# A change to a kernel

A Trainium2 kernel in raw Bass. Each change is traced through the code before it is run; then its result is given, and at the end why.

## The inputs

The reference program's inputs, by name, type and shape:

~~~text
L0_attn_x: float32 [8, 512, 128]
L0_attn_Wq: float32 [128, 128]
L0_attn_bq: float32 [128]
L0_attn_Wk: float32 [128, 128]
L0_attn_bk: float32 [128]
L0_attn_Wv: float32 [128, 128]
L0_attn_bv: float32 [128]
L0_attn_Wl: float32 [128, 128]
L0_attn_bl: float32 [128]
L0_attn_Wo: float32 [128, 128]
L0_attn_bo: float32 [128]
L0_ffn_w_router: float32 [128, 8]
L0_ffn_w1: float32 [8, 128, 512]
L0_ffn_b1: float32 [8, 512]
L0_ffn_w2: float32 [8, 512, 128]
L0_ffn_b2: float32 [8, 128]
L1_attn_W_in: float32 [128, 512]
L1_attn_W_conv: float32 [256, 1, 3]
L1_attn_W_xproj: float32 [256, 96]
L1_attn_W_dt: float32 [64, 256]
L1_attn_b_dt: float32 [256]
L1_attn_W_out: float32 [256, 128]
L1_attn_ln_g: float32 [256]
L1_attn_ln_b: float32 [256]
L1_ffn_router_w: float32 [128, 16]
L1_ffn_gate_w: float32 [16, 128, 64]
L1_ffn_up_w: float32 [16, 128, 64]
L1_ffn_down_w: float32 [16, 64, 128]
L1_ffn_shared_gate_w: float32 [128, 128]
L1_ffn_shared_up_w: float32 [128, 128]
L1_ffn_shared_down_w: float32 [128, 128]
~~~

## The kernel

This version passes the check below. Parts that the changes do not touch are left out, as marked.

~~~python
from contextlib import ExitStack
import concourse.bass as bass
from concourse import mybir
ALU = mybir.AluOpType
ACT = mybir.ActivationFunctionType
F32 = mybir.dt.float32
F32R = mybir.dt.float32r
BF16 = mybir.dt.bfloat16
AX_X = mybir.AxisListType.X
P = 128
B, T, E = 8, 512, 128
TILES = T // P
# ... lines 13 to 16 left out
H, HD = 16, 8
HG = 4
DI, DS, DTR = 256, 16, 64
DC = DI // P
# ... lines 21 to 24 left out
V_BDT, V_G, V_B = 44, 46, 48
NVEC = 50
N_ROWS, N_WEIGHTS = 9, 19
PHASES = ("moe0", "attn", "moe0", "moe1", "ssm", "moe1")
class Chain:
    def __init__(self, eng, sem, per):
        self.eng, self.sem, self.per, self.k, self.base = eng, sem, per, 0, 0
    def begin(self, n):
        self.base, self.k = n * self.per, 0
    def __call__(self, ins):
        self.k += 1
        ins.then_inc(self.sem, 1)
        self.eng.wait_ge(self.sem, self.base + self.k)
    def end(self):
        assert self.k == self.per, (self.k, self.per)
def build(nc, a, out, phases=PHASES):
    nc.disable_value_cache = True
    with ExitStack() as ctx:
# ... lines 43 to 46 left out
        bank = [ctx.enter_context(nc.psum_tensor(f"bank{i}", [P, 512], F32)) for i in range(8)]
# ... lines 48 to 60 left out
        vecs = sb("vecs", [P, NVEC])
# ... lines 62 to 91 left out
        def view(rows, cols, dt=F32, until=None):
            mem["count"] += 1
            return (until or mem[mem["now"]]).enter_context(nc.sbuf_tensor(f"shared{mem['count']}", [rows, cols], dt))[:, :]
# ... lines 95 to 106 left out
        def need(eng, semaphore, value):
            if not isinstance(value, int) or value > 0:
                eng.wait_ge(semaphore, value)
        def prior(b):
            return b - 1 if isinstance(b, int) else (b * (B - 3) + 1) // (B - 2)
        def flat(v):
            return v.rearrange("p a b -> p (a b)")
        def rsqrt(var_sem, k, done):
            nc.gpsimd.nop(nofuse=True)
            nc.gpsimd.tensor_scalar(var[:], mv[:, :, 1], EPS, None, ALU.add).then_inc(var_sem, 1)
            nc.gpsimd.wait_ge(var_sem, k + 1)
            nc.gpsimd.tensor_tensor(rs_y[:], var[:], neg_half[:], ALU.pow).then_inc(done, 1)
        def norm_a(v, f, b):
            chain = Chain(v, ln_chain, LN_STEPS)
# ... lines 121 to 130 left out
            nc.vector.nop(nofuse=True)
# ... lines 132 to 138 left out
        def norm_c(v, f, b):
# ... lines 140 to 142 left out
            for i in range(TILES):
                last = nc.vector.tensor_scalar(xn[:, i, :], x[:, i, :], mv[:, i, 0:1], rs_y[:, i:i + 1], ALU.subtract, ALU.mult)
# ... lines 145 to 151 left out
        def norm_act(f, par):
            nc.scalar.wait_ge(xnT_ps, f + 1)
            nc.scalar.copy(xnT[par][:], bank[7][:]).then_inc(xnT_ready, 1)
        def after_phases(eng, n):
            if n:
                eng.wait_ge(x_upd, B * n)
        def sequences(eng, body, c0=0):
            body(c0, 0, True, False)
            with eng.Fori(0, (B - 2) // 2) as i:
# ... lines 161 to 165 left out
        def load_weights(q):
# ... lines 167 to 181 left out
            for dst, src in weights:
                q.dma_start(dst, src).then_inc(w_loaded, 16)
            assert len(weights) == N_WEIGHTS
        moe_sems = {}
        def moe_phase(n, kind):
# ... lines 187 to 193 left out
            if kind not in moe_sems:
                moe_sems[kind] = {k: sem(f"moe{kind}_{k}") for k in names}
# ... lines 196 to 202 left out
            tmp = [view(P, T) for _ in range(2)]
            acc = [view(P, T) for _ in range(2)]
            xh, xl = ([view(P, T, F32R) for _ in range(2)] for _ in range(2))
            if kind == 0:
                RING = 2 * HC
                with ExitStack() as gone:
                    hid = [view(P, T, F32, gone) for _ in range(RING)]
                hl = [view(P, T, F32R) for _ in range(RING)]
                hh = [view(P, T, F32R) for _ in range(RING)]
                wh, wl_ = (view(P, NE0 * 2 * HID, F32R).rearrange("p (e k h) -> p e k h", e=NE0, k=2) for _ in range(2))
            else:
                hid = [view(P, T) for _ in range(5)]
                silu = [view(P, T) for _ in range(2)]
                gh, gl = (view(P, 2 * IT * P, F32R).rearrange("p (k j m) -> p k j m", k=2, j=IT) for _ in range(2))
# ... lines 217 to 237 left out
            def coef_act(b):
                nc.scalar.wait_ge(s["ct_ps"], b + 1)
                need(nc.scalar, s["row_loaded"], 16 * ROW_DMAS * b)
                nc.scalar.copy(coefT[0:ne, :], bank[6][0:ne, :]).then_inc(s["ct_sb"], 1)
            z, q, r, sel, th = (m[:, :, 0:ne] for m in (lg, rt_a, rt_b, rt_c, rt_th))
            def router_a(v, b):
                chain = Chain(v, s["rt_chain"], RT_STEPS)
# ... lines 245 to 249 left out
                nc.vector.tensor_tensor(z, ps, wide(rt_m), ALU.subtract).then_inc(s["z_ready"], 1)
# ... lines 251 to 255 left out
            def router_b(chain):
                chain(nc.vector.scalar_tensor_tensor(out=r, in0=sel, scalar=-BIG, in1=z, op0=ALU.mult, op1=ALU.add))
# ... lines 258 to 262 left out
                chain(nc.vector.tensor_tensor(sel, q, sel, ALU.add))
            def router_c(v, b, chain):
                v.wait_ge(s["th_ready"], b + 1)
                chain(nc.vector.tensor_scalar(r, th, -1.0, 1.0, ALU.mult, ALU.add))
                chain(nc.vector.reciprocal(r, r))
                chain(nc.vector.scalar_tensor_tensor(out=r, in0=th, scalar=1.0, in1=r, op0=ALU.add, op1=ALU.mult))
                chain(nc.vector.tensor_reduce(rt_n[:], r, AX_X, ALU.add))
# ... lines 270 to 284 left out
            def pool1(b, par, first_, last_):
# ... lines 286 to 288 left out
                for e in range(PAIRS):
                    need(nc.gpsimd, s["hid_ready"], PAIRS * (b - 1) + e + 1)
                    nc.gpsimd.nop(nofuse=True)
                    nc.gpsimd.partition_broadcast(coefB[:, e, :], row[0:1, 8 + e, :]).then_inc(s["bc_half"], 1)
                    nc.gpsimd.wait_ge(s["bc_half"], PAIRS * b + e + 1)
                    nc.gpsimd.nop(nofuse=True)
# ... lines 295 to 304 left out
            def back_dve(v, b):
                v.wait_ge(s["back_ready"], b + 1)
                nc.vector.tensor_tensor(flat(x_of(b % B)), bank[6][:], flat(x_of(b % B)), ALU.add).then_inc(x_upd, 1)
# ... lines 308 to 312 left out
            def xh_act(b, par):
                nc.scalar.wait_ge(xnT_ready, f0 + b + 1)
                nc.scalar.copy(xh[par][:], xnT[par][:]).then_inc(s["xh_ready"], 1)
            def xl_dve(v, b, par):
                v.wait_ge(s["xh_ready"], b + 1)
                nc.vector.tensor_tensor(xl[par][:], xnT[par][:], xh[par][:], ALU.subtract).then_inc(s["xl_ready"], 1)
# ... lines 319 to 325 left out
            def w_hi_act(e):
                nc.scalar.wait_ge(w_staged[e % 2], 32 * (occ * NE0 // 2 + e // 2 + 1))
                nc.scalar.copy(wh[:, e, :, :], staged[e % 2][:]).then_inc(s["w_hi"], 1)
            def w_lo_dve(v, e):
                v.wait_ge(s["w_hi"], NE0 * occ + e + 1)
                nc.vector.tensor_tensor(wl_[:, e, :, :], staged[e % 2][:], wh[:, e, :, :], ALU.subtract).then_inc(s["w_lo"], 1)
# ... lines 332 to 348 left out
            def gelu0(b, k):
# ... lines 350 to 352 left out
                nc.scalar.activation(hid[k % RING][:], bank[k % 4][:], ACT.Gelu_apprx_tanh,
                                     bias=vecs[:, V_B1 + k:V_B1 + k + 1]).then_inc(s["act_done"], 1)
            def hh_act(b, k):
                e, c = k // HC, k % HC
                nc.scalar.wait_ge(s["act_done"], CH * b + k + 1)
                nc.scalar.copy(hh[k % RING][:], hid[k % RING][:]).then_inc(s["hh_ready"], 1)
            def hl_dve(v, b, k):
# ... lines 360 to 366 left out
                nc.vector.tensor_tensor(hl[k % RING][:], hid[k % RING][:], hh[k % RING][:], ALU.subtract).then_inc(s["hl_ready"], 1)
            def combine0(v, b, par, e):
# ... lines 369 to 373 left out
                nc.vector.scalar_tensor_tensor(out=into[:], in0=bank[4 + e % 2][:], scalar=vecs[:, V_B2 + e:V_B2 + e + 1],
                                               in1=coefB[:, e, :], op0=ALU.add, op1=ALU.mult).then_inc(s["y_used"], 1)
            def mix_pool(b, par, e):
# ... lines 377 to 379 left out
                nc.gpsimd.tensor_tensor(acc[par][:], tmp[e % 2][:], acc[par][:], ALU.add).then_inc(s["mixed"], 1)
# ... lines 381 to 434 left out
            def pool0(b, par, first_, last_):
                nc.gpsimd.wait_ge(s["row_loaded"], 16 * (b + 1))
                for e in range(NE0):
                    need(nc.gpsimd, s["y_used"], NE0 * (b - 1) + e + 1)
                    nc.gpsimd.nop(nofuse=True)
# ... lines 440 to 455 left out
            def g_hi_act():
                for k, (j0, j1) in enumerate(SPLITS):
                    nc.scalar.copy(gh[:, :, j0:j1, :], gate_up[:, :, j0:j1, :]).then_inc(s["w_hi"], 1)
            def g_lo_dve(v, k):
                j0, j1 = SPLITS[k]
                v.wait_ge(s["w_hi"], 2 * occ + k + 1)
                nc.vector.tensor_tensor(gl[:, :, j0:j1, :], gate_up[:, :, j0:j1, :], gh[:, :, j0:j1, :],
                                        ALU.subtract).then_inc(s["w_lo"], 1)
# ... lines 464 to 472 left out
            def down1(b, par, j):
                if j == 0:
                    nc.tensor.wait_ge(s["gated"], IT * b + 1)
                    need(nc.tensor, s["acc_ready"], b - 1 if c0 else prior(b))
# ... lines 477 to 577 left out
                else:
                    c.wait_ge(w_loaded, 16 * N_WEIGHTS)
                    g_hi_act()
                router_act(c0)
                coef_act(c0)
                sequences(c, act0 if kind == 0 else act1, c0)
            def vector(v):
                after_phases(v, n)
                xl_dve(v, c0, 0)
                if kind == 0:
                    w_lo_dve(v, 0)
                    w_lo_dve(v, 1)
                else:
                    g_lo_dve(v, 0)
                    g_lo_dve(v, 1)
                router_dve(v, c0)
                sequences(v, lambda b, par, f, l: (dve0 if kind == 0 else dve1)(v, b, par, f, l), c0)
                if kind == 0:
                    combine0(v, c0 + B - 1, 1, NE0 - 2)
                    combine0(v, c0 + B - 1, 1, NE0 - 1)
                else:
                    weigh1(v, c0 + B - 1, 1, IT - 1)
                    sum1(v, c0 + B - 1, 1)
                back_dve(v, c0 + B - 1)
            def gpsimd(g):
                after_phases(g, n)
                sequences(g, pool0 if kind == 0 else pool1, c0)
                if kind == 0:
                    mix_pool(c0 + B - 1, 1, NE0 - 2)
                    mix_pool(c0 + B - 1, 1, NE0 - 1)
            def sync(q):
                if kind == 0:
                    load0(0)
                    load0(1)
                    if n == 0:
                        load_x_rest(q)
                after_phases(q, n)
                sequences(q, sync0 if kind == 0 else row_sp, c0)
            return {"tensor": tensor, "scalar": scalar, "vector": vector, "gpsimd": gpsimd, "sync": sync}
# ... lines 617 to 623 stand in the diff
            saved = {c: sem(f"p{n}_{c}_saved") for c in "qk"}
            ld = [[sem(f"p{n}_qk_loaded{i}{g}") for g in range(H // HG)] for i in range(2)]
            m_ld = [[sem(f"p{n}_m_loaded{i}{g}") for g in range(H // HG)] for i in range(2)]
            new_phase()
            qa = [view(P, H * T, BF16).rearrange("p (h t) -> p h t", h=H) for _ in range(2)]
            ka = [view(P, H * T, BF16).rearrange("p (h t) -> p h t", h=H) for _ in range(2)]
            v_all = view(P, B * TILES * H * (HD + 1)).rearrange("p (n h d) -> p n h d", h=H, d=HD + 1)
            v9 = [view(P, TILES * H * (HD + 1)).rearrange("p (n h d) -> p n h d", h=H, d=HD + 1) for _ in range(2)]
            new_part()
            q_sb, kk_sb, vv_sb, k_sb = (view(P, T) for _ in range(4))
            rest = {"q": view(P, T), "k": view(P, T)}
            parts = {c: [view(P, 3 * T, BF16).rearrange("p (j t) -> p j t", j=3) for _ in range(2)] for c in "qk"}
            new_part()
            probs = [view(P, HG * T).rearrange("p (h t) -> p h t", h=HG) for _ in range(2)]
            o_sb = view(P, T)
            o_tok = view(P, T).rearrange("p (i e) -> p i e", i=TILES)
            ot_sb = view(P, T)
            xbo = view(P, T)
            mneg = view(P, TILES * H).rearrange("p (i h) -> p i h", i=TILES)
            mrest = view(P, TILES * HG).rearrange("p (i h) -> p i h", i=TILES)
            mparts = view(P, TILES * 3 * HG, BF16).rearrange("p (i j h) -> p i j h", i=TILES, j=3)
            rec = view(P, TILES * HG).rearrange("p (i h) -> p i h", i=TILES)
            mT = [[view(3 * HG, T, BF16) for _ in range(H // HG)] for _ in range(2)]
            zero3, ones3 = view(3, T, BF16), view(3, T, BF16)
            scratch = {c: nc.dram_tensor(f"p{n}_{c}_parts", (B, 3, P, T), BF16, kind="Internal").ap() for c in "qk"}
            scale = float(HD) ** -0.5
            STEPS = (H // HG) * TILES
            def pe_a(b, par, first_, last_):
                x = xnT[par][:]
                nc.tensor.wait_ge(xnT_ready, f0 + b + 1)
                for i, (w, ps, sb_) in enumerate(((wq_p[:], "q_ps", "q_sb"), (wk[:], "kk_ps", "kk_sb"), (wv[:], "vv_ps", "vv_sb"))):
                    need(nc.tensor, s[sb_], b)
                    nc.tensor.matmul(bank[i][:], w, x, start=True, stop=True).then_inc(s[ps], 1)
                nc.tensor.wait_ge(s["kk_sb"], b + 1)
                need(nc.tensor, s["k_sb"], b)
                nc.tensor.matmul(bank[3][:], wl_p[:], kk_sb[:], start=True, stop=True).then_inc(s["k_ps"], 1)
                nc.tensor.wait_ge(s["vv_sb"], b + 1)
                need(nc.tensor, s["v_sb"], b)
                for i in range(TILES):
                    last = nc.tensor.matmul(bank[4][:, i * P:(i + 1) * P], vv_sb[:, i * P:(i + 1) * P], wl[:], start=True, stop=True)
                last.then_inc(s["v_ps"], 1)
                if not last_:
                    norm_pe(f0 + b + 1)
            def act_a(b, par, first_, last_):
                def biased(i, ps, dst, at, done, free, count):
                    nc.scalar.wait_ge(s[ps], b + 1)
                    need(nc.scalar, s[free], count)
                    nc.scalar.activation(dst[:], bank[i][:], ACT.Identity, bias=vecs[:, at:at + 1]).then_inc(s[done], 1)
                biased(1, "kk_ps", kk_sb, V_BK, "kk_sb", "k_ps", b)
# ... lines 673 to 693 stand in the diff
                    norm_c(v, f0 + b + 1, b + 1)
                v.wait_ge(s["v_ps"], b + 1)
                nc.vector.tensor_tensor(
                    v_all[:, bass.ds(b * TILES, TILES), :, 0:HD], bank[4][:].rearrange("p (i h d) -> p i h d", i=TILES, d=HD),
# ... lines 698 to 709 stand in the diff
                    nc.sync.dma_start(scratch[c][bass.ds(b, 1)].rearrange("o j p t -> p (o j) t"), parts[c][par][:]).then_inc(saved[c], 16)
            NLD = 7
            M0, M1 = 6 * HD, 6 * HD + 3
            GB = H // HG
            def load(b, par, g):
                q, k = (scratch[c][bass.ds(b, 1)].rearrange("o j (d h) t -> (o j d) h t", h=H)[:, g * HG:(g + 1) * HG, :] for c in "qk")
                hs = slice(g * HG, (g + 1) * HG)
                for r, j, w in ((0, 0, 3), (3, 1, 2), (5, 2, 1)):
                    src = q[j * HD:(j + 1) * HD].unsqueeze(0).to_broadcast([w, HD, HG, T])
                    nc.sync.dma_start(qa[par][r * HD:(r + w) * HD, hs, :], src).then_inc(ld[par][g], 16)
                for r, j, w in ((0, 0, 3), (3, 0, 2), (5, 0, 1)):
                    nc.sync.dma_start(ka[par][r * HD:(r + w) * HD, hs, :], k[j * HD:(j + w) * HD]).then_inc(ld[par][g], 16)
                nc.sync.dma_start(qa[par][M0:M1, hs, :], zero3.unsqueeze(1).to_broadcast([3, HG, T])).then_inc(ld[par][g], 16)
            def max_pe(b, par, t):
                h, i = t // TILES, t % TILES
                if t % (HG * TILES) == 0:
                    nc.tensor.wait_ge(ld[par][h // HG], 16 * NLD * (b // 2 + 1))
                need(nc.tensor, s["mx_read"], H * TILES * b + t - 1)
                nc.tensor.matmul(bank[t % 2][:], qa[par][:, h, i * P:(i + 1) * P], ka[par][:, h, :], start=True, stop=True).then_inc(s["mx_ready"], 1)
            def max_dve(v, b, t):
                h, i = t // TILES, t % TILES
                v.wait_ge(s["mx_ready"], H * TILES * b + t + 1)
                nc.vector.tensor_reduce(mneg[:, i, h:h + 1], bank[t % 2][:], AX_X, ALU.max, negate=True).then_inc(s["mx_read"], 1)
            def msplit_dve(v, b, g):
                chain = Chain(v, s["m_chain"], 3)
                chain.begin(b * (H // HG) + g)
                v.wait_ge(s["mx_read"], H * TILES * b + HG * TILES * (g + 1))
                need(v, s["mT_ps"], b * (H // HG) + g)
                m = mneg[:, :, g * HG:(g + 1) * HG]
                chain(nc.vector.tensor_copy(mparts[:, :, 0, :], m))
                chain(nc.vector.tensor_tensor(mrest[:], m, mparts[:, :, 0, :], ALU.subtract))
                chain(nc.vector.tensor_copy(mparts[:, :, 1, :], mrest[:]))
                chain.end()
                nc.vector.tensor_tensor(mparts[:, :, 2, :], mrest[:], mparts[:, :, 1, :], ALU.subtract).then_inc(s["m_split"], 1)
            def mT_pe(b, g):
                nc.tensor.wait_ge(s["m_split"], b * GB + g + 1)
                for i in range(TILES):
                    last = nc.tensor.transpose(bank[7][:].bitcast(BF16)[0:3 * HG, i * P:(i + 1) * P],
                                               mparts[:, i, :, :].rearrange("p j h -> p (j h)"), identb[:])
                last.then_inc(s["mT_ps"], 1)
            def mT_act(b, par, g):
                nc.scalar.wait_ge(s["mT_ps"], b * GB + g + 1)
                nc.scalar.copy(mT[par][g][:], bank[7][:].bitcast(BF16)[0:3 * HG, 0:T]).then_inc(s["mT_sb"], 1)
# ... lines 753 to 769 left out
            def av_pe(b, par, st):
                g, kt = st // TILES, st % TILES
                nc.tensor.wait_ge(s["exp_done"], H * TILES * b + HG * (st + 1))
                if st == 0:
                    nc.tensor.wait_ge(s["v9_ready"], b + 1)
# ... lines 775 to 780 left out
            def o_act(b, g):
                nc.scalar.wait_ge(s["av_done"], STEPS * b + TILES * (g + 1))
                need(nc.scalar, s["oT_ps"], GB * b + g)
                nc.scalar.copy(o_sb[:], bank[6][:]).then_inc(s["o_sb"], 1)
# ... lines 785 to 805 left out
            def ot_act(b):
                nc.scalar.wait_ge(s["otT_ps"], b + 1)
                nc.scalar.copy(ot_sb[:], bank[7][:]).then_inc(s["ot_sb"], 1)
# ... lines 809 to 813 left out
            def xbo_pool(b):
                need(nc.gpsimd, x_upd, f0 + b)
                nc.gpsimd.tensor_tensor(xbo[:], flat(x_of(b)), flat(bo_bc[:]), ALU.add).then_inc(s["x_bo"], 1)
            def z_dve(v, b):
                v.wait_ge(s["z_ready"], b + 1)
                v.wait_ge(s["x_bo"], b + 1)
                nc.vector.tensor_tensor(flat(x_of(b)), bank[7][:], xbo[:], ALU.add).then_inc(x_upd, 1)
# ... lines 821 to 899 left out
            def pool_b(b, par, first_, last_):
                need(nc.gpsimd, s["av_done"], STEPS * prior(b))
                nc.gpsimd.nop(nofuse=True)
                nc.gpsimd.tensor_copy(v9[par][:].rearrange("p n h d -> p (n h d)"),
                                      v_all[:, bass.ds(b * TILES, TILES), :, :].rearrange("p n h d -> p (n h d)")).then_inc(s["v9_ready"], 1)
                xbo_pool(b)
            def tensor(t):
# ... lines 907 to 910 left out
                nc.tensor.wait_ge(s["k_sb"], B)
                nc.tensor.wait_ge(s["q_sb"], B)
                nc.tensor.wait_ge(s["vv_sb"], B)
                nc.tensor.wait_ge(s["v_sb"], B)
                nc.tensor.wait_ge(s["zeroed"], 6)
                nc.tensor.wait_ge(s["qk_ones"], 32)
# ... lines 917 to 931 left out
            def scalar(c):
                after_phases(c, n)
                sequences(c, act_a)
                nc.scalar.wait_ge(s["q_split"], B)
                nc.scalar.wait_ge(s["k_split"], B)
                nc.scalar.wait_ge(s["v_ps"], B)
                for c_ in "qk":
                    nc.scalar.wait_ge(saved[c_], 16 * B)
# ... lines 940 to 945 left out
            def vector(v):
                after_phases(v, n)
                v.wait_ge(tables_ready, 2)
                for m in (qa[0], ka[0]):
                    nc.vector.memset(m[:], 0.0).then_inc(s["zeroed"], 1)
                nc.vector.memset(bank[6][:], 0.0).then_inc(s["zeroed"], 1)
                nc.vector.memset(v_all[:, :, :, HD:], 1.0).then_inc(s["zeroed"], 1)
                sequences(v, lambda b, par, f, l: dve_a(v, b, par, f, l))
                for c_ in "qk":
                    v.wait_ge(saved[c_], 16 * B)
                v.wait_ge(s["v_ps"], B)
                v.wait_ge(s["k_split"], B)
                nc.vector.memset(zero3, 0.0).then_inc(s["m_consts"], 1)
                nc.vector.memset(ones3, 1.0).then_inc(s["m_consts"], 1)
# ... lines 960 to 964 left out
                o_dve(v, B - 1, GB - 1)
                z_dve(v, B - 1)
                norm_a(v, f0 + B, 0)
                norm_c(v, f0 + B, 0)
            def gpsimd(g):
                g.wait_ge(w_loaded, 16 * N_WEIGHTS)
                g.partition_broadcast(bl_bc[:], bl_bc[0:1, :])
                for i in range(TILES):
                    last = g.partition_broadcast(bo_bc[:, TILES - 1 - i, :], bo_bc[0:1, 0, :])
                for w, w_p in ((wq, wq_p), (wl, wl_p)):
                    last = g.tensor_copy(w_p[:].rearrange("p (d h) -> p d h", d=HD), w[:].rearrange("p (h d) -> p d h", d=HD))
                last.then_inc(tables_ready, 1)
                after_phases(g, n)
                for m in (qa[1], ka[1]):
                    nc.gpsimd.memset(m[:], 0.0).then_inc(s["zeroed"], 1)
                sequences(g, pool_a)
                nc.gpsimd.wait_ge(s["v_sb"], B)
                nc.gpsimd.wait_ge(s["q_split"], B)
                for c_ in "qk":
                    nc.gpsimd.wait_ge(saved[c_], 16 * B)
                sequences(g, pool_b)
                norm_b(f0 + B)
            def sync(q):
                after_phases(q, n)
                sequences(q, sp_a)
                for c_ in "qk":
                    q.wait_ge(saved[c_], 16 * B)
                q.wait_ge(s["zeroed"], 6)
                q.wait_ge(s["m_consts"], 2)
                for m in ka:
                    q.dma_start(m[M0:M1, :, :], ones3.unsqueeze(1).to_broadcast([3, H, T])).then_inc(s["qk_ones"], 16)
                for i in range(2):
                    for g in range(GB):
                        load(i, i, g)
                for g in range(GB - 1):
                    m_sp(0, 0, g)
                sequences(q, sp_b)
            return {"tensor": tensor, "scalar": scalar, "vector": vector, "gpsimd": gpsimd, "sync": sync}
# ... lines 1003 to 1009 stand in the diff
            z_all = view(P, DC * B * T).rearrange("p (c b t) -> p c b t", c=DC, b=B)
            dtlo_all = view(DTR, B * T).rearrange("p (b t) -> p b t", b=B)
            decays = view(1, B * T).rearrange("p (b t) -> p b t", b=B)
            c_all = view(P, B * TILES * DS).rearrange("p (n d) -> p n d", d=DS)
            bs_all = view(P, TILES * B).rearrange("p (i b) -> p i b", i=TILES)
            s_tok = view(P, B * TILES).rearrange("p (b i) -> p b i", b=B)
            decay8, state8 = view(B, T), view(B, T)
            new_part()
            xs_pad = [view(P, T + 2) for _ in range(DC)]
            conv = [view(P, T) for _ in range(DC)]
            xs = [[view(P, T) for _ in range(DC)] for _ in range(2)]
# ... lines 1021 to 1027 stand in the diff
            new_part()
            y = view(P, TILES * DS).rearrange("p (i d) -> p i d", i=TILES)
            yn = view(P, T)
            yg = [view(P, T) for _ in range(DC)]
            yz = [[view(P, T) for _ in range(DC)] for _ in range(2)]
            at_bc, n_bc = DTR, 2 * DS + 1
            def pe_1(b, par, first_, last_):
                nc.tensor.wait_ge(xnT_ready, f0 + b + 1)
                for c in range(DC):
                    need(nc.tensor, s["xs_sb"], DC * b)
                    nc.tensor.matmul(bank[c][:], w_in[:, c * P:(c + 1) * P], xnT[par][:], start=True, stop=True).then_inc(s["xs_ps"], 1)
                for c in range(DC):
                    need(nc.tensor, s["z_act"], DC * b)
                    nc.tensor.matmul(bank[2 + c][:], w_in[:, DI + c * P:DI + (c + 1) * P], xnT[par][:], start=True, stop=True).then_inc(s["xs_ps"], 1)
                if not first_:
                    x_proj(b - 1, 1 - par)
                if not last_:
                    norm_pe(f0 + b + 1)
            def x_proj(b, par):
                nc.tensor.wait_ge(s["xs_act"], DC * (b + 1))
                for c in range(DC):
                    last = nc.tensor.matmul(bank[4][0:DTR, :], w_x[:, c, 0:DTR], xs[par][c][:], start=(c == 0), stop=(c == DC - 1))
                last.then_inc(s["dtlo_ps"], 1)
                for i in range(TILES):
                    for c in range(DC):
                        last = nc.tensor.matmul(bank[5 + par][:, i * n_bc:(i + 1) * n_bc], xs[par][c][:, i * P:(i + 1) * P],
                                                w_x[:, c, at_bc:], start=(c == 0), stop=(c == DC - 1))
                last.then_inc(s["bc_ps"], 1)
            def xs_act(b, par):
                for c in range(DC):
                    nc.scalar.wait_ge(s["conv"], DC * b + c + 1)
                    nc.scalar.activation(xs[par][c][:], conv[c][:], ACT.Silu).then_inc(s["xs_act"], 1)
            def dtlo_act(b):
                nc.scalar.wait_ge(s["dtlo_ps"], b + 1)
                nc.scalar.copy(dtlo_all[:, bass.ds(b, 1), :], bank[4][0:DTR, :]).then_inc(s["dtlo_sb"], 1)
            def act_1(b, par, first_, last_):
                if not first_:
                    xs_act(b - 1, 1 - par)
                for c in range(DC):
                    nc.scalar.wait_ge(s["xs_ps"], 2 * DC * b + c + 1)
                    need(nc.scalar, s["conv"], DC * (b - 1) + c + 1)
                    nc.scalar.copy(xs_pad[c][:, 1:T + 1], bank[c][:]).then_inc(s["xs_sb"], 1)
# ... lines 1070 to 1076 left out
            def conv_dve(chain, v, b, c):
# ... lines 1078 to 1080 left out
                chain(nc.vector.tensor_scalar(conv[c][:], xs_pad[c][:, 1:T + 1], w[1], None, ALU.mult))
                chain(nc.vector.scalar_tensor_tensor(out=conv[c][:], in0=xs_pad[c][:, 0:T], scalar=w[0], in1=conv[c][:],
                                                     op0=ALU.mult, op1=ALU.add))
                nc.vector.scalar_tensor_tensor(out=conv[c][:], in0=xs_pad[c][:, 2:T + 2], scalar=w[2], in1=conv[c][:],
                                               op0=ALU.mult, op1=ALU.add).then_inc(s["conv"], 1)
            def bs_dve(v, b, par):
                chain = Chain(v, s["bs_chain"], 2)
                chain.begin(b)
                v.wait_ge(s["bc_ps"], b + 1)
                nc.vector.tensor_copy(bcx[:], bank[5 + par][:, 0:TILES * n_bc].rearrange("p (i n) -> p i n", i=TILES)).then_inc(s["bc_sb"], 1)
                v.wait_ge(s["bc_sb"], b + 1)
                chain(nc.vector.tensor_tensor(bx[:], bcx[:, :, 0:DS], bcx[:, :, 2 * DS:].to_broadcast([P, TILES, DS]), ALU.mult))
                chain(nc.vector.tensor_reduce(bs_all[:, :, bass.ds(b, 1)], bx[:], AX_X, ALU.add))
                chain.end()
                nc.vector.tensor_copy(c_all[:, bass.ds(b * TILES, TILES), :], bcx[:, :, DS:2 * DS]).then_inc(s["bs"], 1)
                v.wait_ge(s["bs"], b + 1)
            def dve_1(v, b, par, first_, last_):
                if not last_:
                    norm_a(v, f0 + b + 1, b + 1)
                chain = Chain(v, s["conv_chain"], 2 * DC)
                chain.begin(b)
                conv_dve(chain, v, b, 0)
                if not last_:
                    norm_c(v, f0 + b + 1, b + 1)
                for c in range(1, DC):
                    conv_dve(chain, v, b, c)
                chain.end()
                if not first_:
                    bs_dve(v, b - 1, 1 - par)
            def pe_2(b, par, first_, last_):
                for c in range(DC):
                    need(nc.tensor, s["e_sb"], prior(b))
                    last = nc.tensor.matmul(bank[2 * par + c][:], w_dt[:, c * P:(c + 1) * P],
                                            dtlo_all[:, bass.ds(b, 1), :].rearrange("p o t -> p (o t)"), start=True, stop=True)
                last.then_inc(s["dt_ps"], 1)
                if not first_:
                    mean_pe(b - 1, 1 - par)
            def mean_pe(b, par):
                nc.tensor.wait_ge(s["dsum"], b + 1)
# ... lines 1120 to 1134 stand in the diff
                nc.scalar.wait_ge(s["e_sb"], b + 1)
                need(nc.scalar, s["dsum"], b)
                nc.scalar.activation(ln_t[:], e_t[:], ACT.Ln, bias=1.0).then_inc(s["ln"], 1)
            def decay_act(b, par):
                nc.scalar.wait_ge(s["dm_ps"], b + 1)
                nc.scalar.activation(decays[0:1, bass.ds(b, 1), :], bank[4 + par][0:1, :], ACT.Exp, scale=-1.0).then_inc(s["decay"], 1)
# ... lines 1141 to 1150 stand in the diff
                nc.vector.tensor_tensor(d[:], d[:], ln_t[:, 1, :], ALU.add).then_inc(s["dsum"], 1)
            def dve_4a(v, b):
                chain = Chain(v, s["y_chain"], 2)
                chain.begin(b)
                chain(nc.vector.tensor_tensor(y[:], c_all[:, bass.ds(b * TILES, TILES), :],
                                              s_tok[:, bass.ds(b, 1), :].rearrange("p o i -> p (o i)").unsqueeze(2).to_broadcast([P, TILES, DS]),
                                              ALU.mult))
                for i in range(TILES):
                    last = nc.vector.bn_stats(stats[:, i, :], y[:, i, :])
                chain(last)
                nc.vector.nop(nofuse=True)
                for i in range(TILES):
# ... lines 1163 to 1168 stand in the diff
                    last = nc.vector.tensor_scalar(yn[:, i * P:(i + 1) * P].rearrange("p (r d) -> p r d", d=DS),
                                                   y[:, i, :].unsqueeze(1).to_broadcast([P, P // DS, DS]),
                                                   mv[:, i, 0:1], rs_y[:, i:i + 1], ALU.subtract, ALU.mult)
                last.then_inc(s["yn"], 1)
                v.wait_ge(s["yn"], b + 1)
            def dve_4b(v, b, par):
                for c in range(DC):
                    v.wait_ge(s["yg"], DC * b + c + 1)
                    need(v, s["z_ready"], prior(b))
                    nc.vector.tensor_tensor(yz[par][c][:], yg[c][:], z_all[:, c, bass.ds(b, 1), :].rearrange("p o t -> p (o t)"),
                                            ALU.mult).then_inc(s["yz"], 1)
            def dve_4c(v, b, par):
                v.wait_ge(s["z_ready"], b + 1)
                nc.vector.tensor_tensor(flat(x_of(b)), bank[2 + par][:], flat(x_of(b)), ALU.add).then_inc(x_upd, 1)
            def dve_4(v, b, par, first_, last_):
                if not last_:
                    dve_4a(v, b + 1)
# ... lines 1186 to 1191 stand in the diff
                for i in range(TILES):
                    last = nc.tensor.transpose(bank[par][:, i * P:(i + 1) * P], yn[:, i * P:(i + 1) * P], ident[:])
                last.then_inc(s["ynT_ps"], 1)
                if not first_:
                    z_pe4(b - 1, 1 - par)
            def z_pe4(b, par):
                nc.tensor.wait_ge(s["yz"], DC * (b + 1))
                need(nc.tensor, x_upd, f0 + b - 1)
                for i in range(TILES):
                    for c in range(DC):
                        last = nc.tensor.matmul(bank[2 + par][:, i * P:(i + 1) * P], yz[par][c][:, i * P:(i + 1) * P], w_out[:, c, :],
                                                start=(c == 0), stop=(c == DC - 1))
                last.then_inc(s["z_ready"], 1)
            def act_4(b, par, first_, last_):
                nc.scalar.wait_ge(s["ynT_ps"], b + 1)
                for c in range(DC):
                    need(nc.scalar, s["yz"], DC * (b - 1) + c + 1)
                    nc.scalar.activation(yg[c][:], bank[par][:], ACT.Identity, bias=vecs[:, V_B + c:V_B + c + 1],
                                         scale=vecs[:, V_G + c:V_G + c + 1]).then_inc(s["yg"], 1)
            def tensor(t):
                after_phases(t, n)
                t.wait_ge(w_loaded, 16 * N_WEIGHTS)
                sequences(t, pe_1)
                x_proj(B - 1, 1)
                nc.tensor.wait_ge(s["dtlo_sb"], B)
                nc.tensor.wait_ge(s["z_act"], DC * B)
                nc.tensor.wait_ge(s["bs"], B)
                sequences(t, pe_2)
                mean_pe(B - 1, 1)
                for i in range(TILES):
                    last = nc.tensor.transpose(bank[6][0:B, i * P:(i + 1) * P], bs_all[:, i, :], ident[:])
                last.then_inc(s["bs_ps"], 1)
                nc.tensor.wait_ge(s["scanned"], 1)
                for i in range(TILES):
                    last = nc.tensor.transpose(bank[6][:, i * B:(i + 1) * B], state8[:, i * P:(i + 1) * P], ident[0:B, 0:B])
                last.then_inc(s["s_ps"], 1)
                sequences(t, pe_4)
                z_pe4(B - 1, 1)
                norm_pe(f0 + B)
            def scalar(c):
                after_phases(c, n)
                nc.scalar.wait_ge(s["edges"], 2 * DC)
                sequences(c, act_1)
                xs_act(B - 1, 1)
                dtlo_act(B - 1)
                nc.scalar.wait_ge(s["bc_ps"], B)
                nc.scalar.wait_ge(s["bs"], B)
                sequences(c, act_2)
                decay_act(B - 1, 1)
                nc.scalar.wait_ge(s["dm_ps"], B)
                sequences(c, act_4)
                norm_act(f0 + B, 0)
            def vector(v):
                after_phases(v, n)
                v.wait_ge(w_loaded, 16 * N_WEIGHTS)
                for c in range(DC):
                    for e in (0, T + 1):
                        nc.vector.memset(xs_pad[c][:, e:e + 1], 0.0).then_inc(s["edges"], 1)
                v.wait_ge(s["edges"], 2 * DC)
                sequences(v, lambda b, par, f, l: dve_1(v, b, par, f, l))
                bs_dve(v, B - 1, 1)
                v.wait_ge(s["xs_act"], DC * B)
                v.wait_ge(s["bs"], B)
                v.wait_ge(s["bc_ps"], B)
                sequences(v, lambda b, par, f, l: dve_2(v, b, par, f, l))
                v.wait_ge(s["bs_ps"], 1)
                v.wait_ge(s["decay_rows"], 16)
                nc.vector.tensor_tensor_scan(state8[:], decay8[:], bank[6][0:B, :], 0.0, ALU.mult, ALU.add).then_inc(s["scanned"], 1)
                v.wait_ge(s["s_ps"], 1)
                nc.vector.tensor_copy(s_tok[:].rearrange("p b i -> p i b"),
                                      bank[6][:, 0:TILES * B].rearrange("p (i b) -> p i b", i=TILES)).then_inc(s["s_tok"], 1)
                v.wait_ge(s["s_tok"], 1)
# ... lines 1264 to 1269 stand in the diff
                norm_c(v, f0 + B, 0)
            def y_pool(b, par, first_, last_):
                nc.gpsimd.wait_ge(s["y_mv"], b + 1)
                rsqrt(s["y_var"], b, s["y_rs"])
            def gpsimd(g):
                after_phases(g, n)
                sequences(g, lambda b, par, f, l: None if l else norm_b(f0 + b + 1))
                sequences(g, y_pool)
                norm_b(f0 + B)
            def sync(q):
                q.wait_ge(s["decay"], B)
                q.dma_start(decay8[:], decays[0:1, :, :]).then_inc(s["decay_rows"], 16)
            return {"tensor": tensor, "scalar": scalar, "vector": vector, "gpsimd": gpsimd, "sync": sync}
        make = {"attn": attn_phase, "ssm": ssm_phase, "moe0": lambda n: moe_phase(n, 0), "moe1": lambda n: moe_phase(n, 1)}
        plan = [make[p](n) for n, p in enumerate(phases)]
        new_phase()
        block = ctx.enter_context(nc.Block())
        ov = out.rearrange("b (i p) e -> p (b i) e", p=P)
        r1 = lambda v: v.rearrange("(o n) -> o n", o=1)
        @block.sync
        def _(q):
            q.dma_start(x_res[:, 0:TILES, :], xv[:, 0:TILES, :]).then_inc(x_first, 16)
            q.dma_start(wr0[:], a["L0_ffn_w_router"]).then_inc(x_first, 16)
            rows = [
                (V_B1, a["L0_ffn_b1"].rearrange("e (c p) -> (e c) p", p=P)), (V_B2, a["L0_ffn_b2"]),
                (V_BK, r1(a["L0_attn_bk"])), (V_BV, r1(a["L0_attn_bv"])),
                (V_BDT, a["L1_attn_b_dt"].rearrange("(c p) -> c p", p=P)),
                (V_G, a["L1_attn_ln_g"].rearrange("(c p) -> c p", p=P)),
                (V_B, a["L1_attn_ln_b"].rearrange("(c p) -> c p", p=P))]
            for at, v in rows:
                q.dma_start(vec_rows[at:at + v.shape[0], :], v).then_inc(rows_loaded, 16)
            for at, v in ((V_BQ, a["L0_attn_bq"]), (V_BL, a["L0_attn_bl"])):
                q.dma_start(vec_rows[at:at + 1, :].rearrange("o (d h) -> o d h", d=HD),
                            v.rearrange("(o h d) -> o d h", o=1, d=HD),
                            allow_slow_non_contiguous=True).then_inc(rows_loaded, 16)
            assert len(rows) + 2 == N_ROWS
            if phases[0] != "moe0":
                load_x_rest(q)
# ... lines 1308 to 1316 left out
        def _(g):
# ... lines 1318 to 1332 left out
        def _(c):
            c.wait_ge(vecs_ps, 1)
            nc.scalar.copy(vecs[:], bank[0][:, 0:NVEC]).then_inc(vecs_ready, 1)
# ... lines 1336 to 1339 left out
        def _(v):
# ... lines 1341 to 1348 left out
        def _(t):
# ... lines 1350 to 1376 left out
~~~

## The check

Each version is built for the chip and then run in the instruction-level simulator with its race detector on. The run must end, and the outputs must be finite and agree with the reference within bounds. A version can fail by a data race, a semaphore race, a deadlock, NaN or inf, wrong values, a read of memory that it has not written, or a refusal by the build. The simulator fills memory that was never written with NaN and refuses most reads of bytes that still belong to an earlier tile.

## Change 1, to the kernel above

~~~diff
--- before.py
+++ after.py
@@ -617,7 +617,7 @@
         def attn_phase(n):
             f0 = B * n
             names = ("q_ps", "kk_ps", "vv_ps", "k_ps", "v_ps", "q_sb", "kk_sb", "vv_sb", "k_sb", "v_sb", "q_split", "k_split",
-                     "q_chain", "k_chain", "zeroed", "m_consts", "qk_ones", "v9_ready", "mx_ready", "mx_read", "m_chain",
+                     "q_chain", "k1", "k_rest", "k2", "zeroed", "m_consts", "qk_ones", "v9_ready", "mx_ready", "mx_read", "m_chain",
                      "m_split", "mT_ps", "mT_sb", "st_ready", "exp_done", "av_done", "o_sb", "oT_ps", "o_tok", "o_chain",
                      "otT_ps", "ot_sb", "z_ready", "x_bo")
             s = {k: sem(f"p{n}_{k}") for k in names}
@@ -673,21 +673,35 @@
                 biased(2, "vv_ps", vv_sb, V_BV, "vv_sb", "v_ps", b)
                 biased(0, "q_ps", q_sb, V_BQ, "q_sb", "q_split", b)
                 biased(3, "k_ps", k_sb, V_BL, "k_sb", "k_split", b)
+                k1_act(b, par)
                 if not last_:
                     norm_act(f0 + b + 1, 1 - par)
-            def split(eng, c, src, b, par):
-                eng.wait_ge(s[c + "_sb"], b + 1)
-                need(eng, saved[c], 16 * b)
-                chain = Chain(eng, s[c + "_chain"], 3)
+                k2_act(b, par)
+            def split_q(v, b, par):
+                v.wait_ge(s["q_sb"], b + 1)
+                need(v, saved["q"], 16 * b)
+                chain = Chain(v, s["q_chain"], 3)
                 chain.begin(b)
-                p_, r = parts[c][par], rest[c]
-                eng.nop(nofuse=True)
-                chain(eng.tensor_copy(p_[:, 0, :], src[:]))
-                chain(eng.tensor_tensor(r[:], src[:], p_[:, 0, :], ALU.subtract))
-                eng.nop(nofuse=True)
-                chain(eng.tensor_copy(p_[:, 1, :], r[:]))
+                p_, r = parts["q"][par], rest["q"]
+                chain(nc.vector.tensor_copy(p_[:, 0, :], q_sb[:]))
+                chain(nc.vector.tensor_tensor(r[:], q_sb[:], p_[:, 0, :], ALU.subtract))
+                chain(nc.vector.tensor_copy(p_[:, 1, :], r[:]))
                 chain.end()
-                eng.tensor_tensor(p_[:, 2, :], r[:], p_[:, 1, :], ALU.subtract).then_inc(s[c + "_split"], 1)
+                nc.vector.tensor_tensor(p_[:, 2, :], r[:], p_[:, 1, :], ALU.subtract).then_inc(s["q_split"], 1)
+            def k1_act(b, par):
+                nc.scalar.wait_ge(s["k_sb"], b + 1)
+                need(nc.scalar, saved["k"], 16 * b)
+                nc.scalar.copy(parts["k"][par][:, 0, :], k_sb[:]).then_inc(s["k1"], 1)
+            def k2_act(b, par):
+                nc.scalar.wait_ge(s["k_rest"], b + 1)
+                nc.scalar.copy(parts["k"][par][:, 1, :], rest["k"][:]).then_inc(s["k2"], 1)
+            def split_k(b, par):
+                nc.gpsimd.wait_ge(s["k1"], b + 1)
+                need(nc.gpsimd, s["k_split"], b)
+                nc.gpsimd.tensor_tensor(rest["k"][:], k_sb[:], parts["k"][par][:, 0, :], ALU.subtract).then_inc(s["k_rest"], 1)
+                nc.gpsimd.wait_ge(s["k2"], b + 1)
+                nc.gpsimd.tensor_tensor(parts["k"][par][:, 2, :], rest["k"][:], parts["k"][par][:, 1, :],
+                                        ALU.subtract).then_inc(s["k_split"], 1)
             def dve_a(v, b, par, first_, last_):
                 if not last_:
                     norm_a(v, f0 + b + 1, b + 1)
@@ -698,12 +712,11 @@
                     bl_bc[:].rearrange("p (h d) -> p h d", d=HD).unsqueeze(1).to_broadcast([P, TILES, H, HD]),
                     ALU.add).then_inc(s["v_sb"], 1)
                 need(v, s["q_split"], b)
-                split(nc.vector, "q", q_sb, b, par)
+                split_q(v, b, par)
             def pool_a(b, par, first_, last_):
                 if not last_:
                     norm_b(f0 + b + 1)
-                need(nc.gpsimd, s["k_split"], b)
-                split(nc.gpsimd, "k", k_sb, b, par)
+                split_k(b, par)
             def sp_a(b, par, first_, last_):
                 for c in "qk":
                     nc.sync.wait_ge(s[c + "_split"], b + 1)
@@ -1003,7 +1016,7 @@
         def ssm_phase(n):
             f0 = B * n
             names = ("xs_ps", "xs_sb", "edges", "conv_chain", "conv", "xs_act", "z_act", "dtlo_ps", "dtlo_sb", "bc_ps", "bc_sb",
-                     "bs_chain", "bs", "dt_ps", "relu", "e_sb", "ln", "dsum_chain", "dsum", "dm_ps", "decay", "decay_rows",
+                     "bs_chain", "bs", "dt_ps", "relu", "abs", "e_sb", "ln", "dsum_chain", "dsum", "dm_ps", "decay", "decay_rows",
                      "bs_ps", "scanned", "s_ps", "s_tok", "y", "y_chain", "y_mv", "y_var", "y_rs", "yn", "ynT_ps", "yg", "yz", "z_ready")
             s = {k: sem(f"p{n}_{k}") for k in names}
             new_phase()
@@ -1021,7 +1034,7 @@
             bcx = view(P, TILES * (2 * DS + 1)).rearrange("p (i n) -> p i n", i=TILES)
             bx = view(P, TILES * DS).rearrange("p (i d) -> p i d", i=TILES)
             new_part()
-            relu_t = [view(P, DC * T).rearrange("p (c t) -> p c t", c=DC) for _ in range(2)]
+            relu_t = view(P, DC * T).rearrange("p (c t) -> p c t", c=DC)
             e_t = view(P, DC * T).rearrange("p (c t) -> p c t", c=DC)
             ln_t = view(P, DC * T).rearrange("p (c t) -> p c t", c=DC)
             dsum_t = [view(P, T) for _ in range(2)]
@@ -1120,15 +1133,11 @@
                 nc.tensor.matmul(bank[4 + par][0:1, :], w_x[:, 0, DTR + 2 * DS:], dsum_t[par][:], start=True, stop=True).then_inc(s["dm_ps"], 1)
             def act_2(b, par, first_, last_):
                 nc.scalar.wait_ge(s["dt_ps"], b + 1)
-                need(nc.scalar, s["dsum"], prior(b))
-                for c in range(DC):
-                    bias = vecs[:, V_BDT + c:V_BDT + c + 1]
-                    nc.scalar.activation(relu_t[par][:, c, :], bank[2 * par + c][:], ACT.Relu, bias=bias).then_inc(s["relu"], 1)
                 need(nc.scalar, s["ln"], b)
                 for c in range(DC):
                     bias = vecs[:, V_BDT + c:V_BDT + c + 1]
-                    nc.scalar.activation(e_t[:, c, :], bank[2 * par + c][:], ACT.Abs, bias=bias).then_inc(s["relu"], 1)
-                nc.scalar.wait_ge(s["relu"], 2 * DC * (b + 1))
+                    nc.scalar.activation(e_t[:, c, :], bank[2 * par + c][:], ACT.Abs, bias=bias).then_inc(s["abs"], 1)
+                nc.scalar.wait_ge(s["abs"], DC * (b + 1))
                 nc.scalar.activation(e_t[:], e_t[:], ACT.Exp, scale=-1.0).then_inc(s["e_sb"], 1)
                 if not first_:
                     decay_act(b - 1, 1 - par)
@@ -1141,10 +1150,14 @@
             def dve_2(v, b, par, first_, last_):
                 chain = Chain(v, s["dsum_chain"], 2)
                 chain.begin(b)
-                v.wait_ge(s["relu"], 2 * DC * b + DC)
+                for c in range(DC):
+                    v.wait_ge(s["abs"], DC * b + c + 1)
+                    nc.vector.tensor_scalar(relu_t[:, c, :], bank[2 * par + c][:], vecs[:, V_BDT + c:V_BDT + c + 1], 0.0, ALU.add,
+                                            ALU.max).then_inc(s["relu"], 1)
+                v.wait_ge(s["relu"], DC * (b + 1))
                 need(v, s["dm_ps"], prior(b))
                 d = dsum_t[par]
-                chain(nc.vector.tensor_tensor(d[:], relu_t[par][:, 0, :], relu_t[par][:, 1, :], ALU.add))
+                chain(nc.vector.tensor_tensor(d[:], relu_t[:, 0, :], relu_t[:, 1, :], ALU.add))
                 v.wait_ge(s["ln"], b + 1)
                 chain(nc.vector.tensor_tensor(d[:], d[:], ln_t[:, 0, :], ALU.add))
                 chain.end()
@@ -1163,6 +1176,7 @@
                     last = nc.vector.bn_aggr(mv[:, i, :], stats[:, i, :])
                 last.then_inc(s["y_mv"], 1)
                 chain.end()
+            def yn_dve(v, b):
                 v.wait_ge(s["y_rs"], b + 1)
                 need(v, s["ynT_ps"], b)
                 for i in range(TILES):
@@ -1186,6 +1200,8 @@
                 dve_4b(v, b, par)
                 if not first_:
                     dve_4c(v, b - 1, 1 - par)
+                if not last_:
+                    yn_dve(v, b + 1)
             def pe_4(b, par, first_, last_):
                 nc.tensor.wait_ge(s["yn"], b + 1)
                 need(nc.tensor, s["yg"], DC * prior(b))
@@ -1264,6 +1280,7 @@
                 v.wait_ge(s["dm_ps"], B)
                 v.wait_ge(s["decay"], B)
                 dve_4a(v, 0)
+                yn_dve(v, 0)
                 sequences(v, lambda b, par, f, l: dve_4(v, b, par, f, l))
                 dve_4c(v, B - 1, 1)
                 norm_a(v, f0 + B, 0)
~~~

### Trace

1. Hunks in order.
- H1: attention semaphores; `k_chain` goes, `k1`, `k_rest`, `k2` come.
- H2: `act_a` gains `k1_act` and `k2_act`; `split` becomes `split_q` (VectorE) and `split_k` (GpSimd plus ScalarE copies). It touches `k_sb`, `rest["k"]`, `parts["k"][par]`, `saved`.
- H3: `dve_a` calls `split_q`; `pool_a` calls `split_k`, and the `k_split` wait moves inside it.
- H4: SSM semaphore `abs` added.
- H5: `relu_t` goes from two buffers to one, so later views of the part shift.
- H6: `act_2` drops the Relu and the `dsum` wait; Abs increments `abs`.
- H7: `dve_2` computes the relu from `bank[2 * par + c]` into `relu_t`.
- H8 to H10: the tail of `dve_4a` becomes `yn_dve`, called at the end of `dve_4` and once before the loop.

2. K split, data. Does each access wait for its writer? `k1_act` waits `k_sb >= b+1` and `saved["k"] >= 16*b`. The Pool subtract waits `k1 >= b+1`; its write of `rest["k"]` follows `k_split >= b`, which follows `k2 >= b`, so both earlier readers are done. `k2_act` waits `k_rest >= b+1`. The next `k_sb` write has `need(k_split, b)`. For b=0: k1=1, k_rest=1, k2=1, k_split=1; b=7 ends at 8, matching `wait_ge(s["k_split"], B)`. Pool's write of slot 2 is behind the `saved` wait through `k1`. Every edge has its line.

3. K split, cycles. ScalarE `norm_act(f0+b+1)` needs `xnT_ps`, from `norm_pe`, which needs `norm_c`, which needs Pool's `norm_b(f0+b+1)`. That call stands before `split_k(b)` in `pool_a`, so Pool issues it without ScalarE. `k1_act` precedes `norm_act`, and `k2_act` needs only the first Pool subtract. No cycle. Operands are SBUF on GpSimd and bf16 SBUF outputs on ScalarE, both legal. `split_q` keeps three chained steps with `per=3`.

4. `relu_t` as one buffer. The write for b+1 follows the chained read `chain(tensor_tensor(d, relu_t[:,0], relu_t[:,1]))`, whose wait is `dsum_chain >= 2b+1`. The read follows `relu >= DC*(b+1)`: 2, 4, … 16. Space shrinks by 4096 bytes. The new instruction has one PSUM tensor input, a pointer scalar and an SBUF fp32 output, which is legal. `vecs` was already read by VectorE in the MoE phase. Closed.

5. Removed wait `need(dsum, prior(b))` in `act_2`. It guarded `relu_t[par]` only. `ln_t` keeps `need(nc.scalar, s["dsum"], b)`, and `e_t` keeps `need(ln, b)`. Nothing on ScalarE is left exposed.

6. ScalarE against VectorE on one bank. VectorE reads `bank[2*par+c]` after `abs >= DC*b+c+1`, so the Abs read of that bank is complete. ScalarE's next Abs reads the other bank (c+1), and trip b+1 uses the other pair. No two readers share a bank without an order between them.

7. TensorE's rewrite of `bank[2*par+c]` against the new VectorE reader. Banks: b=0 uses 0,1; b=1 uses 2,3; b=2 uses 0,1 again. The passing code had ScalarE as the only reader, and `need(nc.tensor, s["e_sb"], prior(b))` covered it. For b=2, `prior` gives (2·5+1)//6 = 1, so `e_sb >= 1`: the Exp of trip 0. That says nothing about VectorE's reads of trip 0. Is another TensorE wait ahead of the b=2 matmuls? `pe_2(1)` ends with `mean_pe(0, 0)`, which has `nc.tensor.wait_ge(s["dsum"], 1)`. `dsum` reaches 1 at the last instruction of `dve_2(0)`, issued after `v.wait_ge(s["relu"], 2)`, so both relu reads of banks 0 and 1 are complete. The TensorE sequencer passes that wait before issuing `pe_2(2)`. For b=5: `pe_2(4)` ran `mean_pe(3)`, `dsum >= 4`, covering trip 3 on banks 2,3. For b=7: `mean_pe(5)`, `dsum >= 6`, covering trip 5. For b=1 banks 2,3 have no earlier trip. The `dsum` wait closes it.

8. After the loop. `mean_pe(B-1, 1)` waits `dsum >= 8` before `pe_4` writes `bank[par]` and `z_pe4` writes `bank[2+par]`. All VectorE relu reads are finished by then.

9. Cycles in the dt part. VectorE(b) waits `abs`, from ScalarE(b), which waits `dt_ps >= b+1` and `ln >= b`. TensorE issues the dt matmuls of b after `dsum >= b-1`. VectorE(b) also needs `dm_ps >= prior(b)` = b-1, from `mean_pe(b-2)`, which needs `dsum >= b-1`, already posted. ScalarE's Ln(b) needs `dsum >= b` and `decay_act(b-1)` needs `dm_ps >= b`, both resting on VectorE(b-1). Every wait points backward. `abs` counts 2 per trip, ending at 16, and each wait value names one Abs, since ScalarE's queue is strict FIFO per the Trainium skill, "PSUM — Partial Sum Buffer". The value is unchanged: max(x+bias, 0).

10. `yn_dve` moved. VectorE order in trip b is now `dve_4a(b+1)`, `dve_4b(b)`, `dve_4c(b-1)`, `yn_dve(b+1)`. `yn_dve(b+1)` reads `y`, `mv`, `rs_y` after `y_rs >= b+2`; none of `dve_4b`, `dve_4c` touches them. It ends with `v.wait_ge(s["yn"], b + 1)`, so `dve_4a(b+2)` overwrites `y`, `stats`, `mv` only after it completes. The `yn` write waits `ynT_ps >= b+1`. The `y_mv` increment of `dve_4a(b+1)` lets Pool rewrite `var` and `rs_y`, after `yn_dve(b)` finished with `rs_y`. `dve_4a` keeps two chain steps.

11. Cycles there. `dve_4b(b)` needs `yg`, from `act_4(b)`, needing `ynT_ps >= b+1`, from `pe_4(b)`, needing `yn >= b+1`. That is posted at the end of trip b-1, or by the added `yn_dve(v, 0)` for b=0. `dve_4c(b-1)` needs `z_pe4(b-1)`, which follows in `pe_4(b)` and needs `yz >= DC*b`, posted in trip b-1. The last trip b=7 skips both calls, with `yn` at 8 from trip 6. `norm_a(f0+B)` rewrites `mv` after that final `yn` wait. Counts agree.

12. Address shift from H5. `e_t`, `ln_t`, `dsum_t` move down 4096 bytes over the first part's views. The entry waits stand: ScalarE `bc_ps`, `bs`; VectorE `xs_act`, `bs`, `bc_ps`. VectorE now writes `relu_t` at the start of the part, after `xs_act >= DC*B`, which follows the last use of `xs_pad` and `conv`. The third part's overlap is behind `dm_ps >= B` and `decay >= B`. The body of `new_part` is left out, as is the semaphore total, which grows by three.

13. Weighing. No step reached a fault. The riskiest new access is VectorE's read of `bank[2 * par + c]` in `dve_2`, which the `e_sb` wait does not cover; `nc.tensor.wait_ge(s["dsum"], b + 1)` in `mean_pe` closes it one trip before the rewrite. The residual risk lies in the shifted views and the semaphore count. The version should pass.

Verdict before the run: it passes the check (chance of passing: 80 in 100).

### Result

The version passed the check.

## Why change 1 passed

A near version failed with a data race:

~~~text
PsumBankConflict: PSUM bank conflict (core 0): Activation READ(bank0) and the earlier DVE READ(bank0) both use PSUM bank 0, partitions 0-31, and nothing orders them: the earlier instruction is DVE instruction #2757 and engine Activation is only synchronized with DVE instructions through #2756.
[cut]
~~~

From that version to this one:

~~~diff
--- before.py
+++ after.py
@@ -1151,6 +1151,6 @@
                 chain = Chain(v, s["dsum_chain"], 2)
                 chain.begin(b)
-                v.wait_ge(s["dt_ps"], b + 1)
                 for c in range(DC):
+                    v.wait_ge(s["abs"], DC * b + c + 1)
                     nc.vector.tensor_scalar(relu_t[:, c, :], bank[2 * par + c][:], vecs[:, V_BDT + c:V_BDT + c + 1], 0.0, ALU.add,
                                             ALU.max).then_inc(s["relu"], 1)
~~~

The weakest place is `bank[2 * par + c]` in the dt part, which now has two readers on different engines: the Abs in `act_2` on ScalarE and the new `tensor_scalar` in `dve_2` on VectorE. The Trainium skill, "PSUM — Partial Sum Buffer", states that two engines must not access one bank and quadrant at once, reads against reads included; the message applies the same rule. In the kernel before the change ScalarE was the only reader of these banks in this part.

The near version waited only on `v.wait_ge(s["dt_ps"], b + 1)`. ScalarE waits on the same count, so both engines were released onto bank 0 with no order between them. That fits "Activation READ(bank0) and the earlier DVE READ(bank0)"; the pair is likely the c=0 Abs and the c=0 relu, which the message does not name.

This version has `v.wait_ge(s["abs"], DC * b + c + 1)`: for b=0, value 1 releases bank 0 and value 2 releases bank 1, each after its Abs completes. TensorE's rewrite two trips later is held by `nc.tensor.wait_ge(s["dsum"], b + 1)` in `mean_pe`; a version without that wait is not run. The chip is not run.

The trace in hindsight. Step 6 decided it: it named the `abs` wait that the near version lacks. Step 7 closed the TensorE rewrite, and its counts hold; step 13 ranked that risk first, while the near version's fault was the ScalarE and VectorE read pair of step 6. Step 9 has one wrong count: it gives `prior(b)` as b-1, but for the loop's first b the formula gives (1·5+1)//6 = 1, so `dve_2` there waits for `dm_ps >= 1`, from `mean_pe(0)`. That needs `dsum >= 1`, which trip 0 posts, so the finding of no cycle stands. Step 12 rested on the left-out body of `new_part` and the left-out semaphore total; step 3 rested on the left-out `norm_pe`, `norm_b` and part of `norm_c`. The pass settles, for the build and the simulator, the shifted views and the semaphore total, which is three higher (four names added, `k_chain` removed).

To carry over. When one read of a PSUM bank moves to a second engine while the first engine still reads it, check that a semaphore orders the two readers bank by bank, since a shared wait on the matmul does not. Also check that the next matmul into that bank waits for the new reader.
